# A change to a kernel

A Trainium2 kernel in raw Bass. Each change is traced through the code before it is run; then its result is given, and at the end why.

## The inputs

The reference program's inputs, by name, type and shape:

~~~text
x: float32 [4, 1024, 512]
cond_1024: float32 [4, 512]
L0_cond_ln_g: float32 [512]
L0_cond_ln_b: float32 [512]
L0_cond_Wg: float32 [512, 512]
L0_cond_bg: float32 [512]
L0_cond_Wb: float32 [512, 512]
L0_cond_bb: float32 [512]
L0_cond_Wqkv: float32 [1536, 512]
L0_cond_bqkv: float32 [1536]
L0_cond_Wp: float32 [512, 512]
L0_cond_bp: float32 [512]
L0_cond_W1: float32 [2048, 512]
L0_cond_b1: float32 [2048]
L0_cond_W2: float32 [512, 2048]
L0_cond_b2: float32 [512]
~~~

## The kernel

This version passes the check below. Parts that the changes do not touch are left out, as marked.

~~~python
from contextlib import ExitStack
import concourse.bass as bass
from concourse import mybir
ALU = mybir.AluOpType
ACT = mybir.ActivationFunctionType
AX = mybir.AxisListType
F32 = mybir.dt.float32
FR = mybir.dt.float32r
F16 = mybir.dt.float16
# ... lines 10 to 43 stand in the diff
    H = D // HD
    DC = D // 128
    NV = B * H
    NT = B * N // 128
    ITERS = NV // 4
    PAIRS = NT // 2
    LEAD = N // 256 + 1
    QW = N // 4
    ROOT = float(D) ** 0.5
    SLOTS = 8
    LAST_TILES = PAIRS - LEAD
    FIRST_OUTS = H // 4
    END = ITERS - FIRST_OUTS
# ... lines 57 to 59 left out
    v_d = nc.dram_tensor("v_scratch", [NV, 128, N // 128, HD], F32, kind="Internal").ap()
# ... lines 61 to 64 left out
    att_heads = att_d.rearrange("b (h d) (e n) -> (b h) e d n", d=HD, e=4)
# ... lines 66 to 68 left out
    qk_heads = qk_d.rearrange("w b (h d) n -> w (b h) d n", d=HD)
    qk_pairs = qk_d.rearrange("w b (c p) (t n) -> w b t p c n", p=128, n=256)
    v_tiles = v_d.rearrange("(b h) p t c -> b t p h c", b=B)
    with ExitStack() as ctx:
        def sb(name, shape, dt=F32):
            return ctx.enter_context(nc.sbuf_tensor(name, shape, dt))
        def sem(name):
            return ctx.enter_context(nc.semaphore(name))
        ps_st = ctx.enter_context(nc.psum_tensor("ps_st", [128, 3, 512], F32))
        ps_a = ctx.enter_context(nc.psum_tensor("ps_a", [128, 2, 512], F32))
        ps_o = ctx.enter_context(nc.psum_tensor("ps_o", [128, 512], F32))
        ps_s = ctx.enter_context(nc.psum_tensor("ps_s", [128, 512], F32))
        ps_w = ctx.enter_context(nc.psum_tensor("ps_w", [128, 512], F32))
# ... lines 82 to 95 left out
        p32 = sb("p32", [128, SLOTS, 1024])
        root_s = sb("root_s", [128, HD])
# ... lines 98 to 104 left out
        h_tile = sb("h_tile", [128, 2, D])
# ... lines 106 to 156 left out
        pv_done = sem("pv_done")
        pair_added = sem("pair_added")
        sum_done = sem("sum_done")
# ... lines 160 to 165 left out
        gq_in = sem("gq_in")
        ln_stat = sem("ln_stat")
        ln_pool = sem("ln_pool")
# ... lines 169 to 221 left out
        LATE_HIGH_STEP = {4: 0, 5: 1}
# ... lines 223 to 227 left out
        ONE = 1
# ... lines 229 to 231 left out
        def need(eng, semaphore, value):
            if not isinstance(value, int) or value > 0:
                eng.wait_ge(semaphore, value)
# ... lines 235 to 240 left out
        p_rows = p32[:].rearrange("p a (b n) -> p (a b) n", n=512)
# ... lines 242 to 255 left out
        def ring_items(k):
            if k < 4:
                return [(2 * k, 1, 8 + 2 * k), (2 * k + 1, 1, 9 + 2 * k)]
            items = {4: [(8, 2, 0), (9, 2, 1), (10, 1, 16)], 5: [(11, 2, 2), (12, 2, 3)],
                     6: [(13, 2, 4), (14, 2, 5)], 7: [(15, 2, 6), (16, 2, 7)]}
            return items[k]
        def ring_uses(i, s, k, last):
            uses = []
            for pos, ahead, item in ring_items(k):
                if last and s + ahead > 3:
                    continue
                gone = 2 if last and s == 2 and item == 16 else 0
                uses.append((i + (s + ahead) // 4, (s + ahead) % 4, item,
                             A_LEAD + 17 * (4 * i + s) + pos - gone, (A_LEAD + 17 * s + pos) % 2))
            return uses
        def evacuated(stages, step):
# ... lines 272 to 277 stand in the diff
        def bank_of(fill, lead):
            return LEAD_BANK[fill] if lead else ps_w[:]
        def qk_slot(fill, part, lead):
            if lead and fill > 3:
                return p32[:, fill - 2, part * 512:(part + 1) * 512].bitcast(FR)
            return qkT_s[:, fill % 2, part, :]
        FIN_BANK = [ps_st[:, 0, :], ps_st[:, 1, :], ps_st[:, 2, :], ps_a[:, 0, :], ps_a[:, 1, :], ps_w[:], ps_s[:], ps_o[:]]
# ... lines 285 to 287 left out
        def _(sp):
# ... lines 289 to 295 left out
            for slot, row in ((1, ln_g), (2, ln_b), (3, bg), (4, bb)):
                sp.dma_start(small4[slot], row.rearrange("(a d) -> a d", a=1).to_broadcast([4, D])
# ... lines 298 to 316 left out
            def at_tile(tiles, T):
                per = N // 128
                part = tiles[bass.ds(T // per, 1), bass.ds(T % per, 1)]
# ... lines 320 to 334 left out
            def wait_pairs(pairs):
                for s in range(2):
                    sp.wait_ge(qk_out[s], 64 * pairs + ONE)
                    sp.wait_ge(v_out[s], 16 * pairs + ONE)
# ... lines 339 to 353 left out
            def store_att(v, s):
                slot = s % 2
                sp.wait_ge(o_taken, v + 1)
                for e in range(4):
                    sp.dma_start(att_heads[bass.ds(v, 1), e].rearrange("v d n -> (v d) n"),
                                 o_stage[HD * e:HD * e + HD, slot, 0:QW]).then_inc(att_out[slot], 16)
            def store_sums(v, s):
                slot = s % 2
                sp.wait_ge(s_taken, v + 1)
                for e in range(4):
                    sp.dma_start(sum_t[HD * e:HD * e + HD, s, :], o_stage[HD * e:HD * e + 1, slot, QW:2 * QW]
                                 ).then_inc(att_out[slot], 16)
# ... lines 366 to 380 left out
            def load_residual(pair, a):
                sp.wait_ge(out_summed, 2 * pair + ONE)
# ... lines 383 to 388 left out
            def load_pre(t):
# ... lines 390 to 395 left out
                if t == 0:
                    sp.wait_ge(rcp_out, 16 * LAST + ONE)
# ... lines 398 to 405 left out
            def store_fin(v, s):
                slot = s % 2
                sp.wait_ge(end_normed, s + 1)
                for e in range(4):
                    sp.dma_start(fin_t[HD * s:HD * s + HD, e * QW:(e + 1) * QW], o_stage[HD * e:HD * e + HD, slot, 0:QW]
                                 ).then_inc(att_out[slot], 16)
# ... lines 412 to 426 left out
            for s in range(2):
                sp.wait_ge(qk_out[s], 64 * (LEAD - 1) + ONE)
# ... lines 429 to 437 left out
            for a in range(2):
                sp.wait_ge(v_out[a], 16 * (LEAD - 1) + ONE)
# ... lines 440 to 446 left out
            def iteration(i, tiles, norms, outs, first=False, last=False, gather=False):
                pair = i - FIRST_OUTS
                for s in range(4):
                    u = 4 * i + s
                    for k in range(8):
                        step = 8 * s + k
                        if step == 0:
# ... lines 454 to 458 left out
                            wait_pairs(i + LEAD if tiles else PAIRS)
# ... lines 460 to 482 left out
                        if last and step == 5:
                            sp.wait_ge(out_pool, 10 * pair + ONE)
# ... lines 485 to 489 left out
                        if outs and step == OUT_LOAD_STEP and not last:
                            sp.wait_ge(out_pool, 10 * pair + ONE)
                            load_gain(go_s, go_in, pair)
                            sp.wait_ge(rcp_out, 16 * i + ONE)
# ... lines 494 to 512 left out
            for half in range(2):
                sp.wait_ge(fin_normed, half + 1)
                for e in range(2):
                    sp.dma_start(fin_t[3 * HD:4 * HD, e * QW + half * 128:e * QW + half * 128 + 128],
                                 o_stage[HD * e:HD * e + HD, 1, half * 128:half * 128 + 128]).then_inc(fin_in[half], 16)
# ... lines 518 to 525 left out
        def _(pe):
            f_ident = ident[:]
            def split_product(dst, left, right, count=range(12)):
                for n in count:
                    c, (lp, rp) = n // 3, SPLIT[n % 3]
                    mm = pe.matmul(dst, left[:, lp, c, :], right[:, rp, c, :], start=(n == 0), stop=(n == 11))
                return mm
            pe.wait_ge(id_ready, 1)
            for c in range(len(chunks)):
# ... lines 535 to 541 left out
                for d in range(DC):
                    mm = pe.transpose(bank[:, d * 128:(d + 1) * 128], raw_slot[c % 8][:, d * 128:(d + 1) * 128], f_ident)
                mm.then_inc(w_turned, 1)
                if c == NG - 1:
                    pe.wait_ge(s_small, 80)
                    for d in range(DC):
                        mm = pe.transpose(ps_w[:, d * 4:d * 4 + 4], small4[0][:, d * 128:(d + 1) * 128], f_ident[0:4, 0:4])
                    mm.then_inc(cond_turned, 1)
                    pe.wait_ge(cond_ready, 1)
                    for m in range(2):
                        for d in range(DC):
                            mm = pe.matmul(ps_a[0:4, m, :], condT[:, d, :],
                                           modT[:, m * DC + d, :], start=(d == 0), stop=(d == DC - 1))
                    mm.then_inc(mod_ready, 1)
            def stage(pair, fill, part, lead=False, lo=0, hi=6):
                bank = bank_of(fill, lead)
                if part == 0 and lo == 0:
                    before = LEAD_BEFORE[fill] if lead else fill - 1
                    pe.wait_ge(tile_ev, 8 * pair + before + 1 + PAIR_BEFORE)
                if fill < 2:
                    pe.wait_ge(ln_pool, 8 * pair + 4 * fill + 4)
                    for d in range(DC):
                        mm = pe.transpose(bank[:, d * 128:(d + 1) * 128], h_tile[:, fill, d * 128:(d + 1) * 128], f_ident)
                    mm.then_inc(tile_mm, 1)
# ... lines 566 to 568 left out
                if fill < 6:
                    w, chunk = (fill - 2) // 2, 2 * (fill % 2) + part
                    for n in range(2 * lo, 2 * hi):
                        d, (lp, rp) = n // 3, SPLIT[n % 3]
                        mm = pe.matmul(bank[:, part * 256:(part + 1) * 256],
                                       wqkv_s[:, lp, w, d, chunk * 128:(chunk + 1) * 128], hT_s[:, rp, d, :],
                                       start=(n == 0), stop=(n == 11))
                else:
                    tokens = slice((fill - 6) * 128, (fill - 5) * 128)
                    mm = split_product(bank, hT_s[:, :, :, tokens], wqkv_s[:, :, 2], range(6 * part + lo, 6 * part + hi))
                if part == 1 and hi == 6:
                    mm.then_inc(tile_mm, 1)
            def out_part(pair, a, part, lo=0, hi=6):
                P = 2 * pair + a
                if part == 0 and lo == 0:
                    pe.wait_ge(out_lo, P + 1 + OUT_BEFORE)
                    pe.wait_ge(out_summed, P + ONE)
                mm = split_product(ps_w[:], oT_s[:, a], wp_s[:], range(6 * part + lo, 6 * part + hi))
                if part == 1 and hi == 6:
                    mm.then_inc(out_projected, 1)
            def a_item(g, s, item, m, parity):
                v = 4 * g + s
                need(pe, a_used, m - 1)
# ... lines 592 to 600 left out
            def turned_scores(g, s, k, e):
# ... lines 602 to 606 left out
                need(pe, exp_done, 64 * g + 16 * s + ST_AFTER[2 * k + e] + 1)
                pe.matmul(ps_st[:, ST_BANK[2 * k + e], :], k_stack[0:98, s, k * 128:(k + 1) * 128],
                          q_stack[0:98, s, e * 512:(e + 1) * 512], start=True, stop=True).then_inc(st_ready, 1)
            def weighted(g, s, k):
                v = 4 * g + s
                if k == 0:
                    pe.wait_ge(v_in[s], 16 * g + 16)
                    if isinstance(g, int) and (g, s) == (0, 0):
                        pe.wait_ge(tile_ev, 8 * LEAD + PAIR_BEFORE)
                    need(pe, o_taken, v)
                if k % 2 == 0:
                    pe.wait_ge(exp_done, 64 * g + 16 * s + 2 * k + 4)
                for e in range(4):
                    mm = pe.matmul(ps_o[HD * e:HD * e + HD, 0:QW], v_head[:, s, k, :], p32[:, k, e * QW:(e + 1) * QW],
                                   start=(k == 0), stop=(k == 7))
                if k % 2:
                    mm.then_inc(pv_done, 1)
            def pair_sums(g, s, j):
                v = 4 * g + s
                if j == 0:
# ... lines 627 to 633 stand in the diff
                v = 4 * g + s
                if j == 0:
                    pe.wait_ge(s_taken, v)
                for k in (2 * j, 2 * j + 1):
                    for e in range(4):
                        mm = pe.matmul(ps_s[HD * e:HD * e + HD, 0:QW], root_s[:], p32[:, k, e * QW:(e + 1) * QW],
                                       start=(k == 0), stop=(k == 7))
                mm.then_inc(sum_done, 1)
            def fin_part(n):
# ... lines 643 to 645 left out
                for m, (left, rp) in enumerate(((fin_high, 0), (fin_high, 1), (fin_low, 0))):
                    mm = pe.matmul(FIN_BANK[n], left[:, rows], wp_s[:, rp, DC - 1, :], start=False, stop=(m == 2))
                mm.then_inc(fin_projected, 1)
            def pre_part(t):
                pe.wait_ge(pre_low, t + 1)
                if t == 0:
                    pe.wait_ge(out_summed, 2 * END + ONE)
                else:
                    pe.wait_ge(pre_added, t)
                for n in range(9):
                    c, (lp, rp) = n // 3, SPLIT[n % 3]
                    mm = pe.matmul(ps_w[:], oT_s[:, t % 2, lp, c, :], wp_s[:, rp, c, :], start=(n == 0), stop=(n == 8))
                mm.then_inc(pre_projected, 1)
# ... lines 659 to 661 left out
            with pe.Fori(0, LEAD - 1) as p:
# ... lines 663 to 667 left out
            for step in range(LEAD_STEPS):
                for m in range(*LEAD_SPAN.get(step, (0, 0))):
# ... lines 670 to 675 left out
            def iteration(i, tiles, outs, first=False, last=False, turning=False):
                pair = i - FIRST_OUTS
                for s in range(4):
                    for k in range(8):
                        step = 8 * s + k
                        uses = ring_uses(i, s, k, last)
                        def project(at):
                            if last:
                                if at == "end" and step in LATE_MM_STEP:
                                    for part in range(2):
                                        out_part(pair, LATE_MM_STEP[step], part)
# ... lines 687 to 693 stand in the diff
                                    stage(i + LEAD, fill, part, lo=lo, hi=hi)
                                elif fill >= 8 and outs:
                                    if (fill, part, lo) == (8, 0, 0):
                                        pe.wait_ge(tile_ev, 8 * (i + LEAD + 1 if tiles else PAIRS) + PAIR_BEFORE)
                                    out_part(pair, fill - 8, part, lo=lo, hi=hi)
                        project("start")
# ... lines 700 to 702 left out
                        if last and (s, k) == (3, 7):
                            after = None
                        if after:
                            turned_scores(*after, 0)
                        project("mid")
                        for use in uses[1:2]:
# ... lines 709 to 729 stand in the diff
                                    slab_sums(i, s, j)
# ... lines 731 to 740 stand in the diff
            iteration(0, True, False, first=True)
            with pe.Fori(1, FIRST_OUTS) as i:
                iteration(i, True, False)
            with pe.Fori(FIRST_OUTS, LAST_TILES - 1) as i:
                iteration(i, True, True)
            iteration(LAST_TILES - 1, True, True)
            iteration(LAST_TILES, False, True, turning=True)
            with pe.Fori(LAST_TILES + 1, ITERS - 1) as i:
                iteration(i, False, True)
            iteration(ITERS - 1, False, True, last=True)
            for k in range(6, 8):
                weighted(ITERS - 1, 3, k)
# ... lines 753 to 767 left out
        def _(act):
# ... lines 769 to 782 left out
            def tile_high(pair, fill, lead=False):
# ... lines 784 to 790 left out
                act.wait_ge(qk_out[half], 64 * pair + (0 if lead else 32 * w) + ONE)
# ... lines 792 to 799 left out
            def take_out(v, s, end=False):
                act.wait_ge(pv_done, 4 * v + 4)
                if not (isinstance(v, int) and v < 2):
                    act.wait_ge(att_out[s % 2], ATT_LAST if end else 128 * (v // 2))
                nc.scalar.activation(o_stage[:, s % 2, 0:QW], ps_o[:, 0:QW], ACT.Copy).then_inc(o_taken, 1)
            def take_sums(v, s):
                act.wait_ge(sum_done, 4 * v + 4)
                nc.scalar.activation(o_stage[:, s % 2, QW:2 * QW], ps_s[:, 0:QW], ACT.Copy).then_inc(s_taken, 1)
            def pre_split(t):
                act.wait_ge(pre_normed, t + 1)
                if t < 2:
                    act.wait_ge(out_projected, 2 * LATE + t + 1 + OUT_BEFORE)
                else:
                    act.wait_ge(pre_projected, t - 1)
# ... lines 814 to 824 stand in the diff
                tile_high(0, a, lead=True)
            with act.Fori(0, LEAD - 1) as p:
                for fill in range(2, 6):
                    tile_high(p, fill, lead=True)
                for a in range(2):
# ... lines 830 to 832 left out
            def iteration(i, tiles, outs, first=False, last=False, turning=False):
                pair = i - FIRST_OUTS
                for step in range(32):
                    s, k = step // 8, step % 8
                    fill = TAKEN_AT.get(step) if tiles else None
                    if first and step == 2:
                        for half in range(2):
                            act.wait_ge(qk_out[half], 64 * LEAD + ONE)
                    if fill in (0, 1):
                        tile_high(i + LEAD, fill)
                    paired = tiles or (turning and s == 0)
                    exps(i, step, paired)
                    if k == 2 and not (first and s == 0):
                        take_out(4 * i + s - 1, (s + 3) % 4, end=last and s == 3)
                    if k == (6 if paired else 2) and not (first and s == 0):
# ... lines 848 to 854 stand in the diff
                        pre_split(PRE_HIGH_STEP[step])
            iteration(0, True, False, first=True)
            with act.Fori(1, FIRST_OUTS) as i:
                iteration(i, True, False)
            with act.Fori(FIRST_OUTS, LAST_TILES - 1) as i:
                iteration(i, True, True)
            iteration(LAST_TILES - 1, True, True)
            iteration(LAST_TILES, False, True, turning=True)
            with act.Fori(LAST_TILES + 1, ITERS - 1) as i:
                iteration(i, False, True)
            iteration(ITERS - 1, False, True, last=True)
            for half in range(2):
                act.wait_ge(fin_normed, half + 1)
                for e in range(2, 4):
                    nc.scalar.dma_start(fin_t[3 * HD:4 * HD, e * QW + half * 128:e * QW + half * 128 + 128],
                                        o_stage[HD * e:HD * e + HD, 1, half * 128:half * 128 + 128]).then_inc(fin_in[half], 16)
            for half in range(2):
                for slot in range(2):
                    act.wait_ge(att_out[slot], ATT_LAST + 64 * (1 - slot))
# ... lines 874 to 882 left out
        def _(dve):
            V = nc.vector
            V.memset(root_s[:], ROOT)
# ... lines 886 to 894 left out
            def tile_stats(pair, a):
                dve.wait_ge(x_in[a], 16 * pair + 16)
                need(dve, ln_pool, 8 * (pair - 1) + 4 * a + 4)
# ... lines 898 to 902 left out
            V.tensor_tensor(small4[0], ps_a[0:4, 0, :], small4[3], ALU.add).then_inc(gain_chain, 1)
            V.tensor_tensor(small4[4], ps_a[0:4, 1, :], small4[4], ALU.add).then_inc(gain_chain, 1)
# ... lines 905 to 908 left out
            V.tensor_tensor(small4[4], small4[4], small4[2], ALU.add).then_inc(gain_chain, 1)
# ... lines 910 to 918 left out
            def take(pair, fill, lead=False):
# ... lines 920 to 935 left out
                else:
                    a = fill - 6
                    dve.wait_ge(tile_mm, 8 * pair + fill + 1)
                    dve.wait_ge(v_out[a], 16 * pair + ONE)
                    V.tensor_tensor(v_parts[:, a, :, :], bank.rearrange("p (h d) -> p h d", h=H),
                                    bv_s[:].rearrange("p (h d) -> p h d", h=H), ALU.add).then_inc(tile_ev, 1)
            def recips(i):
                for half in range(2):
                    dve.wait_ge(att_out[half], 256 * (i + 1))
                dve.wait_ge(rcp_out, 16 * i + ONE)
                V.reciprocal(rcp_t[:], sum_t[:]).then_inc(rcp_done, 1)
            def out_sum(pair, a):
                P = 2 * pair + a
                dve.wait_ge(out_projected, P + 1 + OUT_BEFORE)
                dve.wait_ge(res_ready, P + 1)
                dve.wait_ge(out_pool, 10 * pair + ONE)
                V.tensor_tensor(h1_t[:, a, :], ps_w[:], res_t[:, a, :], ALU.add).then_inc(out_summed, 1)
            def out_stats(P, a):
                dve.wait_ge(out_summed, P + 1 + ONE)
                stats(h1_t[:, a, :], obn_t[:, a, :], omv_t[:, a, :], out_stat)
            def pre_sum(t):
# ... lines 957 to 959 left out
                V.tensor_tensor(acc[t], ps_w[:], acc[t], ALU.add).then_inc(pre_added, 1)
# ... lines 961 to 967 left out
            def last_norm():
                dve.wait_ge(pv_done, 4 * NV)
                dve.wait_ge(sum_done, 4 * NV)
                dve.wait_ge(att_out[1], ATT_LAST)
                for half in range(2):
                    cols = slice(half * 128, half * 128 + 128)
                    V.reciprocal(fin_rcp[:, cols], ps_s[:, cols]).then_inc(fin_chain, 1)
# ... lines 975 to 988 left out
            def fin_rows(n):
# ... lines 990 to 994 left out
                V.scalar_tensor_tensor(out=acc[t], in0=FIN_BANK[n], scalar=fin_std[:, n, 0:1], in1=gq_s[:, 0, :],
                                       op0=ALU.add, op1=ALU.mult).then_inc(fin_chain, 1)
                done = 6 + n - sum(m < n for m in ACT_TILES)
                dve.wait_ge(fin_chain, done)
                V.scalar_tensor_tensor(out=acc[t], in0=acc[t], scalar=fin_std[:, n, 1:2], in1=FIN_BANK[n],
                                       op0=ALU.mult, op1=ALU.add).then_inc(fin_y, 1)
# ... lines 1001 to 1003 left out
            def ring_row(g, s, m, parity):
                dve.wait_ge(a_ready, m + 1)
                need(dve, row_in[s % 2], 64 * g + 32 * (s // 2))
# ... lines 1007 to 1019 left out
            with dve.Fori(0, LEAD - 1) as p:
# ... lines 1021 to 1026 left out
            for step in range(LEAD_STEPS):
                for m in range(*LEAD_SPAN.get(step, (0, 0))):
# ... lines 1029 to 1031 left out
                    else:
                        ring_item(v, item, m, m % 2)
                    if (v, item) == (0, 15):
                        max_negated(0, 0, m)
                fill = evacuated(LEAD_STAGE, step)
                if fill is not None:
# ... lines 1038 to 1044 stand in the diff
                        step = 8 * s + k
                        uses = ring_uses(i, s, k, last)
                        def ring(some):
                            for g, sa, item, m, parity in some:
                                if item == 16:
                                    ring_row(g, sa, m, parity)
# ... lines 1051 to 1057 stand in the diff
                        ring(uses[:1])
                        if tiles and fill in (0, 1):
                            take(i + LEAD, fill)
                        ring(uses[1:])
                        if split and k == 3:
                            max_negated(*split, A_LEAD + 17 * (4 * i + s) + 7)
                        if tiles and fill in range(2, 8):
                            take(i + LEAD, fill)
                        if step == RECIP_STEP and not first:
                            recips(i - 1)
                        if outs:
                            for a in sums:
                                out_sum(pair, a)
                                if last:
                                    out_stats(2 * pair + a, a)
                        if last and step in PRE_ADD_STEP:
                            pre_sum(PRE_ADD_STEP[step])
                        if last and s > 0 and k == 4:
# ... lines 1076 to 1090 stand in the diff
            last_norm()
            for n in range(8):
                fin_stats(n)
                if n % 2 and n > 1:
                    fin_rows(n - 3)
                    fin_rows(n - 2)
# ... lines 1097 to 1099 left out
        def _(pool):
            G = nc.gpsimd
            for semaphore in start_at_one:
                pool.sem_inc(semaphore, ONE)
# ... lines 1104 to 1106 left out
            G.memset(minus_half[:], -0.5)
            G.memset(eps_s[:], EPS)
            G.memset(zero_s[:], 0.0)
            G.memset(ident[:], 0.0).then_inc(id_zero, 1)
            pool.wait_ge(id_zero, 1)
            G.affine_select(out=ident[:], in_=ident[:], compare_op=ALU.not_equal, fill=1.0, base=0,
                            pattern=[[-1, 128]], channel_multiplier=1).then_inc(id_ready, 1)
            pool.wait_ge(id_ready, 1)
            for a in range(2):
                G.dma_start(mark_d[a], ident[0:1, 0:16]).then_inc(y_out[a], 16)
            def power(mv, std, chain):
                G.tensor_tensor(std[:, 1:2], mv[:, 1:2], eps_s[:, 0:1], ALU.add)
                G.tensor_tensor(std[:, 0:1], zero_s[:, 0:1], mv[:, 0:1], ALU.subtract)
                pool.drain()
                G.tensor_tensor(std[:, 1:2], std[:, 1:2], minus_half[:, 0:1], ALU.pow).then_inc(chain, 1)
                pool.drain()
            def norm_scale(pair, a):
                pool.wait_ge(ln_stat, 2 * pair + a + 1)
                need(pool, tile_mm, 8 * (pair - 1) + a + 1)
                power(mv_t[:, a, :], std_t[:, a, :], ln_pool)
                G.tensor_scalar(h_tile[:, a, :], x_tile[:, a, :], std_t[:, a, 0:1], std_t[:, a, 1:2], ALU.add, ALU.mult
                                ).then_inc(ln_pool, 1)
            def norm_gain(pair, a):
# ... lines 1130 to 1132 left out
                G.tensor_tensor(h, h, gq_s[:, 0, :], ALU.mult).then_inc(ln_pool, 1)
                pool.wait_ge(ln_pool, 8 * pair + 4 * a + 3)
                G.tensor_tensor(h, h, gq_s[:, 1, :], ALU.add).then_inc(ln_pool, 1)
            def out_norm(pair, a):
                pool.wait_ge(att_in[a], 16 * pair + 16)
                pool.wait_ge(scale_in[a], 64 * pair + 64)
                G.tensor_tensor(att_t[:, a], att_t[:, a], scale_t[:, a], ALU.mult).then_inc(out_normed, 1)
            def out_low(pair, a):
                pool.wait_ge(out_hi, 2 * pair + a + 1)
                G.tensor_tensor(oT_s[:, a, 1], att_t[:, a], oT_s[:, a, 0].bitcast(F32), ALU.subtract).then_inc(out_lo, 1)
            def residual(pair, a):
                pool.wait_ge(res_in[a], 16 * pair + 16)
                G.tensor_tensor(res_t[:, a, :], res_t[:, a, :], bp_s[:], ALU.add).then_inc(res_ready, 1)
            def out_scale(pair, a, count, gains=None):
                pool.wait_ge(out_stat, 2 * pair + a + 1)
                pool.wait_ge(y_out[a], 16 * pair + 16)
                power(omv_t[:, a, :], ostd_t[:, a, :], out_pool)
                y = y_t[:, a, :]
                G.tensor_scalar(y, h1_t[:, a, :], ostd_t[:, a, 0:1], ostd_t[:, a, 1:2], ALU.add, ALU.mult
                                ).then_inc(out_pool, 1)
                pool.wait_ge(out_pool, count + 2)
                pool.wait_ge(go_in, 16 * pair + 16 if gains is None else gains)
                G.tensor_tensor(y, y, go_s[:, 0, :], ALU.mult).then_inc(out_pool, 1)
            def out_finish(pair, a, count):
                y = y_t[:, a, :]
                pool.wait_ge(out_pool, count + 3)
                G.tensor_tensor(y, y, go_s[:, 1, :], ALU.add).then_inc(out_pool, 1)
                pool.wait_ge(out_pool, count + 4)
                G.tensor_tensor(y, y, h1_t[:, a, :], ALU.add).then_inc(out_pool, 1)
                pool.wait_ge(out_pool, count + 5)
                G.dma_start(out_rows[bass.ds((2 * pair + a) * 128, 128), :], y).then_inc(y_out[a], 16)
            def acc_add(t):
                pool.wait_ge(acc_in[t // 4], 64)
                G.tensor_tensor(acc[t], acc[t], bp_s[:], ALU.add).then_inc(acc_ready, 1)
            def pre_norm(t):
                pool.wait_ge(pre_in[t % 2], 80 * (t // 2) + 80)
                rows = att_t[:, t % 2, 0:DC - 1]
                G.tensor_tensor(rows, rows, scale_t[:, t % 2, 0:DC - 1], ALU.mult).then_inc(pre_normed, 1)
            def pre_rest(t):
                pool.wait_ge(pre_high, t + 1)
                both = oT_s[:, t % 2, :, 0:DC - 1]
                G.tensor_tensor(both[:, 1], att_t[:, t % 2, 0:DC - 1], both[:, 0].bitcast(F32), ALU.subtract).then_inc(pre_low, 1)
            def last_iteration(i):
                count = 10 * LATE + ONE
                for step in range(32):
                    s, k = step // 8, step % 8
                    if step == 1:
                        finish_late(LATE - 1, 0)
                    if step == 3:
                        for a in range(2):
                            out_norm(LATE, a)
                    if step == 5:
                        for a in range(2):
                            out_low(LATE, a)
                    if step == 7:
                        finish_late(LATE - 1, 1)
                        for a in range(2):
                            residual(LATE, a)
                    if step == 11:
                        out_scale(LATE, 0, count)
# ... lines 1193 to 1196 left out
                    if step == 13:
                        out_finish(LATE, 0, count)
                    if step == 15:
                        out_scale(LATE, 1, count + 5)
                    if step == 17:
                        out_finish(LATE, 1, count + 5)
            def fin_power(m):
                pool.wait_ge(fin_stat, 2 * m + 2)
                both = slice(2 * m, 2 * m + 2)
                G.tensor_tensor(fin_std[:, both, 1], fin_mv[:, both, 1], eps_s[:], ALU.add)
                G.tensor_tensor(fin_std[:, both, 0], zero_s[:], fin_mv[:, both, 0], ALU.subtract)
                pool.drain()
                G.tensor_tensor(fin_std[:, both, 1], fin_std[:, both, 1], minus_half[:], ALU.pow).then_inc(fin_pow, 1)
            def fin_last(n, taken, count):
                t = FIN_ORDER[n]
                if n in ACT_TILES:
                    pool.wait_ge(fin_act, taken)
                    G.tensor_tensor(acc[t], acc[t], gq_s[:, 0, :], ALU.mult).then_inc(fin_pool, 1)
                    pool.wait_ge(fin_pool, count + 1)
                    G.tensor_tensor(acc[t], acc[t], fin_copy[ACT_TILES.index(n)], ALU.add).then_inc(fin_pool, 1)
                    pool.wait_ge(fin_pool, count + 2)
                else:
# ... lines 1219 to 1226 stand in the diff
            pool.wait_ge(bv_ready, 2)
            for a in range(2):
                norm(0, a)
            with pool.Fori(0, LEAD - 1) as p:
                for a in range(2):
# ... lines 1232 to 1234 left out
            def finish_late(pair, part):
                count = 10 * pair + 5 + ONE
                if part == 0:
                    out_scale(pair, 1, count)
                else:
                    out_finish(pair, 1, count)
            def iteration(i, tiles, norms, outs, first=False, late=True, gather=False):
                pair = i - FIRST_OUTS
                ahead = i + LEAD
                for step in range(32):
                    s, k = step // 8, step % 8
                    if k in PAIR_ADD_STEP and (tiles or (gather and s == 0 and k < 4)):
                        j = PAIR_ADD_STEP[k]
                        if j < 2:
# ... lines 1249 to 1274 stand in the diff
            iteration(FIRST_OUTS, True, True, True, late=False)
            with pool.Fori(FIRST_OUTS + 1, LAST_TILES - 1) as i:
                iteration(i, True, True, True)
            iteration(LAST_TILES - 1, True, False, True)
            iteration(LAST_TILES, False, False, True, gather=True)
            with pool.Fori(LAST_TILES + 1, ITERS - 1) as i:
                iteration(i, False, False, True)
# ... lines 1282 to 1305 left out
~~~

## The check

Each version is built for the chip and then run in the instruction-level simulator with its race detector on. The run must end, and the outputs must be finite and agree with the reference within bounds. A version can fail by a data race, a semaphore race, a deadlock, NaN or inf, wrong values, a read of memory that it has not written, or a refusal by the build. The simulator fills memory that was never written with NaN and refuses most reads of bytes that still belong to an earlier tile.

## Change 1, to the kernel above

~~~diff
--- before.py
+++ after.py
@@ -10,34 +10,52 @@
 BF16 = mybir.dt.bfloat16
 EPS = 1e-05
 SPLIT = [(0, 0), (0, 1), (1, 0)]
-PROJECTED = {(0, "start"): [(0, 0, 0, 6)], (1, "start"): [(1, 0, 0, 6)],
-             (2, "mid"): [(2, 0, 0, 6)], (2, "end"): [(2, 1, 0, 6)]}
-for _fill in range(3, 10):
-    PROJECTED[4 * _fill - 8, "end"] = [(_fill, 0, 0, 6)]
-    PROJECTED[4 * _fill - 6, "mid"] = [(_fill, 1, 0, 3)]
-    PROJECTED[4 * _fill - 6, "end"] = [(_fill, 1, 3, 6)]
-for _step in (4, 12, 20, 28):
-    _fill = _step // 4 + 2
-    PROJECTED[_step, "end"] = [(_fill, 0, 0, 3)]
-    PROJECTED[_step, "last"] = [(_fill, 0, 3, 6)]
-EVACUATED = {0: 0, 1: 1, 2: 3, 3: 7, 4: 11, 5: 15, 6: 19, 7: 23, 8: 27, 9: 31}
+PROJECTED = {(0, "start"): [(0, 0, 0, 6)], (0, "end"): [(1, 0, 0, 6)],
+             (2, "end"): [(2, 0, 0, 6)], (3, "mid"): [(2, 1, 0, 3)], (3, "end"): [(2, 1, 3, 6)]}
+for _fill in range(3, 9):
+    PROJECTED[4 * _fill - 7, "end"] = [(_fill, 0, 0, 4)]
+    PROJECTED[4 * _fill - 6, "mid"] = [(_fill, 0, 4, 6)]
+    PROJECTED[4 * _fill - 6, "end"] = [(_fill, 1, 0, 2)]
+    PROJECTED[4 * _fill - 5, "mid"] = [(_fill, 1, 2, 4)]
+    PROJECTED[4 * _fill - 5, "end"] = [(_fill, 1, 4, 6)]
+PROJECTED[29, "end"] = [(9, 0, 0, 6)]
+PROJECTED[30, "mid"] = [(9, 1, 0, 3)]
+PROJECTED[30, "end"] = [(9, 1, 3, 6)]
+EVACUATED = {0: 0, 1: 1, 2: 4, 3: 8, 4: 12, 5: 16, 6: 20, 7: 24, 8: 28, 9: 31}
+PROJECTED_SHORT = {}
+for _fill in (8, 9):
+    PROJECTED_SHORT[4 * _fill - 8, "end"] = [(_fill, 0, 0, 6)]
+    PROJECTED_SHORT[4 * _fill - 6, "mid"] = [(_fill, 1, 0, 3)]
+    PROJECTED_SHORT[4 * _fill - 6, "end"] = [(_fill, 1, 3, 6)]
+PROJECTED_SHORT[28, "end"] = [(9, 0, 0, 3)]
+PROJECTED_SHORT[28, "last"] = [(9, 0, 3, 6)]
+EVACUATED_SHORT = {8: 27, 9: 31}
 LN_STEP = {5: 0, 7: 1}
-OUT_STATS_STEP = {28: 0, 31: 1}
-PAIR_ADD_STEP = {0: 2, 2: 3, 4: 0, 6: 1}
-LATE_STEP = {1: 0, 3: 1}
-NORM_SCALE_STEP = {7: 0, 11: 1}
-NORM_GAIN_STEP = {9: 0, 13: 1}
-RESIDUAL_STEP = {15: 0, 16: 1}
-OUT_NORM_STEP = {18: 0, 19: 1}
-OUT_LOW_STEP = {21: 0, 23: 1}
-OUT_SCALE_STEP = {29: 0}
-OUT_FINISH_STEP = {31: 0}
-V_STORE_STEP = {21: 0, 25: 1}
+OUT_STATS_STEP = {29: 0}
+OUT_STATS_LATE = 2
+OUT_STATS_SHORT = {28: 0, 31: 1}
+PAIR_ADD_STEP = {1: 2, 2: 3, 5: 0, 6: 1}
+OUT_SCALE_STEP = {31: 0}
+OUT_FINISH_LATE = {3: 0, 11: 1}
+OUT_SCALE_LATE = {7: 1}
+RESIDUAL_STEP = {12: 0, 24: 1}
+NORM_SCALE_STEP = {15: 0, 16: 1}
+NORM_GAIN_STEP = {19: 0, 28: 1}
+OUT_NORM_STEP = {20: 0, 24: 1}
+OUT_LOW_STEP = {23: 0, 27: 1}
+OUT_HIGH_STEP = {22: 0, 25: 1}
+LATE_SHORT = {1: 0, 3: 1}
+RESIDUAL_SHORT = {15: 0, 16: 1}
+OUT_NORM_SHORT = {18: 0, 19: 1}
+OUT_LOW_SHORT = {21: 0, 23: 1}
+OUT_SCALE_SHORT = {29: 0}
+OUT_FINISH_SHORT = {31: 0}
+OUT_HIGH_SHORT = {19: 0, 21: 1}
+V_STORE_STEP = {22: 0, 26: 1}
 RECIP_STEP = 9
 RECIP_STORE_STEP = 10
 RESIDUAL_LOAD_STEP = 1
 OUT_LOAD_STEP = 14
-OUT_HIGH_STEP = {19: 0, 21: 1}
 def conditioned_attention(nc, x, cond, ln_g, ln_b, Wg, bg, Wb, bb, Wqkv, bqkv, Wp, bp, out):
     B, N, D = x.shape
     HD = 32
@@ -272,6 +290,8 @@
             stage = stages.get(step - 1)
             return stage[0] if stage and (stage[1] == 1 or stage[0] < 2) else None
         TAKEN_AT = {step: fill for fill, step in EVACUATED.items()}
+        TAKEN_SHORT = {step: fill for fill, step in EVACUATED_SHORT.items()}
+        SUM_SLOT = [2, 3, 6, 7]
         W_BANK = [ps_st[:, 0, :], ps_st[:, 1, :], ps_st[:, 2, :], ps_s[:]]
         LEAD_BANK = W_BANK + [ps_st[:, 0, :], ps_st[:, 1, :], ps_w[:], ps_o[:]]
         LEAD_BEFORE = [4 - 8, 5 - 8, 2 - 8, 3 - 8, 0, 1, 6 - 8, 7 - 8]
@@ -627,7 +647,7 @@
                     need(pe, s_taken, v)
                 pe.wait_ge(pair_added, 16 * g + 4 * s + j + 1)
                 for e in range(4):
-                    mm = pe.matmul(ps_s[HD * e:HD * e + HD, 0:QW], root_s[:], p32[:, 2 * j + 1, e * QW:(e + 1) * QW],
+                    mm = pe.matmul(ps_s[HD * e:HD * e + HD, 0:QW], root_s[:], p32[:, SUM_SLOT[j], e * QW:(e + 1) * QW],
                                    start=(j == 0), stop=(j == 3))
                 mm.then_inc(sum_done, 1)
             def slab_sums(g, s, j):
@@ -687,7 +707,7 @@
                                 if at == "end" and step in PRE_MM_STEP:
                                     pre_part(PRE_MM_STEP[step])
                                 return
-                            for fill, part, lo, hi in PROJECTED.get((step, at), ()):
+                            for fill, part, lo, hi in (PROJECTED if tiles else PROJECTED_SHORT).get((step, at), ()):
                                 if fill < 8 and tiles:
                                     if fill == 0 and outs:
                                         pe.wait_ge(out_summed, 2 * pair + ONE)
@@ -709,21 +729,28 @@
                             a_item(*use)
                         if after:
                             turned_scores(*after, 1)
-                        if last:
+                        if last or tiles:
                             for use in uses[2:]:
                                 a_item(*use)
                         before = (i - (s == 0), (s - 1) % 4)
-                        if k % 2:
-                            behind = not (first and s == 0)
-                            paired = tiles or (turning and s == 0 and k < 7)
-                            if paired and k == 7:
-                                pair_sums(i, s, 0)
-                            elif paired and behind:
-                                pair_sums(*before, (k + 1) // 2)
+                        behind = not (first and s == 0)
+                        finishing = turning and s == 0
+                        if k == 0 and behind and (tiles or finishing):
+                            for j in (0, 1):
+                                pair_sums(*before, j)
+                            for j in range(4, 8):
+                                weighted(*before, j)
+                        if k == 4 and behind and (tiles or finishing):
+                            for j in (2, 3):
+                                pair_sums(*before, j)
+                        if k == 4 and tiles:
+                            for j in range(4):
+                                weighted(i, s, j)
+                        if k % 2 and not tiles:
                             for j in (k - 3, k - 2):
                                 if j >= 0:
                                     weighted(i, s, j)
-                                elif behind:
+                                elif not finishing:
                                     weighted(*before, j + 8)
                             if turning and s == 0 and k == 7:
                                 for j in (0, 1):
@@ -731,10 +758,10 @@
                             elif turning and s == 1 and k == 1:
                                 for j in (2, 3):
                                     slab_sums(*before, j)
-                            elif not paired:
+                            elif not finishing:
                                 slab_sums(*(before if k == 1 else (i, s)), (k - 3) // 2 % 4)
                         project("end")
-                        if not last:
+                        if not last and not tiles:
                             for use in uses[2:]:
                                 a_item(*use)
                         project("last")
@@ -814,11 +841,12 @@
                 nc.scalar.activation(oT_s[:, t % 2, 0, 0:DC - 1], att_t[:, t % 2, 0:DC - 1], ACT.Copy).then_inc(pre_high, 1)
             def exps(i, step, paired):
                 n, k = 64 * i + 2 * step, step % 8
-                freed = 16 * i + 4 * (step // 8) + k // 2 - 3
+                j = 2 * (k // 4) + k % 2 if paired else k // 2
+                freed = 16 * i + 4 * (step // 8) + j - 3
                 for e in range(2):
                     act.wait_ge(st_ready, n + e + 1)
                     if e == 0:
-                        need(act, pair_added if paired and k % 2 == 0 else sum_done, freed)
+                        need(act, pair_added if paired and k not in SUM_SLOT else sum_done, freed)
                     nc.scalar.activation(p32[:, k, e * 512:(e + 1) * 512], ps_st[:, ST_BANK[2 * k + e], :], ACT.Exp
                                          ).then_inc(exp_done, 1)
             for a in range(2):
@@ -848,7 +876,7 @@
                         take_sums(4 * i + s - 1, (s + 3) % 4)
                     if fill in (2, 3, 4, 5):
                         tile_high(i + LEAD, fill)
-                    highs = LATE_HIGH_STEP if last else OUT_HIGH_STEP
+                    highs = LATE_HIGH_STEP if last else OUT_HIGH_STEP if tiles else OUT_HIGH_SHORT
                     if outs and step in highs:
                         out_high(pair, highs[step])
                     if last and step in PRE_HIGH_STEP:
@@ -1038,7 +1066,7 @@
                     take(LEAD - 1, fill, lead=True)
                 if step in (2, 5):
                     tile_stats(LEAD, step // 3)
-            def iteration(i, tiles, norms, outs, first=False, last=False):
+            def iteration(i, tiles, norms, outs, first=False, last=False, late=True, closing=False):
                 pair = i - FIRST_OUTS
                 for s in range(4):
                     for k in range(8):
@@ -1051,7 +1079,7 @@
                                 else:
                                     ring_item(sa, item, m, parity)
                         split = None if last and s == 3 else (i + (s + 1) // 4, (s + 1) % 4)
-                        fill = TAKEN_AT.get(step)
+                        fill = (TAKEN_AT if tiles else TAKEN_SHORT).get(step)
                         sums = [fill - 8] if fill in (8, 9) else []
                         if last:
                             sums = [LATE_SUM_STEP[step]] if step in LATE_SUM_STEP else []
@@ -1076,15 +1104,19 @@
                             end_norm(4 * i + s - 1, s - 1)
                         if norms and step in LN_STEP:
                             tile_stats(i + LEAD + 1, LN_STEP[step])
-                        if outs and step in OUT_STATS_STEP and not last:
-                            a = OUT_STATS_STEP[step]
+                        if outs and tiles and late and step == OUT_STATS_LATE:
+                            out_stats(2 * pair - 1, 1)
+                        stats_at = OUT_STATS_SHORT if not tiles or closing else OUT_STATS_STEP
+                        if outs and step in stats_at and not last:
+                            a = stats_at[step]
                             out_stats(2 * pair + a, a)
             iteration(0, True, True, False, first=True)
             with dve.Fori(1, FIRST_OUTS) as i:
                 iteration(i, True, True, False)
-            with dve.Fori(FIRST_OUTS, LAST_TILES - 1) as i:
+            iteration(FIRST_OUTS, True, True, True, late=False)
+            with dve.Fori(FIRST_OUTS + 1, LAST_TILES - 1) as i:
                 iteration(i, True, True, True)
-            iteration(LAST_TILES - 1, True, False, True)
+            iteration(LAST_TILES - 1, True, False, True, closing=True)
             with dve.Fori(LAST_TILES, ITERS - 1) as i:
                 iteration(i, False, False, True)
             iteration(ITERS - 1, False, False, True, last=True)
@@ -1219,8 +1251,9 @@
                     pool.wait_ge(fin_y, taken)
                 G.tensor_tensor(acc[t], acc[t], gq_s[:, 1, :], ALU.add).then_inc(fin_ready, 1)
             def pair_add(g, s, j):
-                pool.wait_ge(pv_done, 16 * g + 4 * s + j + 1)
-                G.tensor_tensor(p32[:, 2 * j + 1, :], p32[:, 2 * j, :], p32[:, 2 * j + 1, :], ALU.add).then_inc(pair_added, 1)
+                slot = SUM_SLOT[j]
+                pool.wait_ge(pv_done, 16 * g + 4 * s + 2 * (j // 2) + 2)
+                G.tensor_tensor(p32[:, slot, :], p32[:, slot - 2, :], p32[:, slot, :], ALU.add).then_inc(pair_added, 1)
             def norm(pair, a):
                 norm_scale(pair, a)
                 norm_gain(pair, a)
@@ -1249,26 +1282,35 @@
                             pair_add(i, s, j)
                         elif not (first and s == 0):
                             pair_add(i - (s == 0), (s - 1) % 4, j)
-                    if outs and late and step in LATE_STEP:
-                        finish_late(pair - 1, LATE_STEP[step])
+                    if outs and late and tiles:
+                        if step in OUT_FINISH_LATE:
+                            a = OUT_FINISH_LATE[step]
+                            out_finish(pair - 1, a, 10 * pair - 10 + 5 * a + ONE)
+                        if step in OUT_SCALE_LATE:
+                            finish_late(pair - 1, 0)
+                    if outs and not tiles:
+                        if gather and step == 0:
+                            out_finish(pair - 1, 0, 10 * pair - 10 + ONE)
+                        if step in LATE_SHORT:
+                            finish_late(pair - 1, LATE_SHORT[step])
+                    if outs and tiles and step in OUT_LOW_STEP:
+                        out_low(pair, OUT_LOW_STEP[step])
                     if norms and step in NORM_SCALE_STEP:
                         norm_scale(ahead + 1, NORM_SCALE_STEP[step])
                     if norms and step in NORM_GAIN_STEP:
                         norm_gain(ahead + 1, NORM_GAIN_STEP[step])
                     if gather and step in ACC_ADD_STEP:
                         acc_add(ACC_ADD_STEP[step])
-                    if outs and step in RESIDUAL_STEP:
-                        residual(pair, RESIDUAL_STEP[step])
-                    if outs and step in OUT_NORM_STEP:
-                        out_norm(pair, OUT_NORM_STEP[step])
-                    if outs and step in OUT_LOW_STEP:
-                        out_low(pair, OUT_LOW_STEP[step])
-                    if outs and step in OUT_SCALE_STEP:
-                        a = OUT_SCALE_STEP[step]
-                        out_scale(pair, a, 10 * pair + 5 * a + ONE)
-                    if outs and step in OUT_FINISH_STEP:
-                        a = OUT_FINISH_STEP[step]
-                        out_finish(pair, a, 10 * pair + 5 * a + ONE)
+                    if outs and step in (RESIDUAL_STEP if tiles else RESIDUAL_SHORT):
+                        residual(pair, (RESIDUAL_STEP if tiles else RESIDUAL_SHORT)[step])
+                    if outs and step in (OUT_NORM_STEP if tiles else OUT_NORM_SHORT):
+                        out_norm(pair, (OUT_NORM_STEP if tiles else OUT_NORM_SHORT)[step])
+                    if outs and not tiles and step in OUT_LOW_SHORT:
+                        out_low(pair, OUT_LOW_SHORT[step])
+                    if outs and step in (OUT_SCALE_STEP if tiles else OUT_SCALE_SHORT):
+                        out_scale(pair, 0, 10 * pair + ONE)
+                    if outs and not tiles and step in OUT_FINISH_SHORT:
+                        out_finish(pair, 0, 10 * pair + ONE)
             iteration(0, True, True, False, first=True)
             with pool.Fori(1, FIRST_OUTS) as i:
                 iteration(i, True, True, False)
~~~

### Trace

**Step 1. Hunks in order.**
- Tables: `PROJECTED`/`EVACUATED` are respaced and `_SHORT` copies serve iterations without tiles. The Pool, DVE and ACT step tables move; `PAIR_ADD_STEP` becomes {1:2, 2:3, 5:0, 6:1}.
- `SUM_SLOT = [2, 3, 6, 7]` and `TAKEN_SHORT` are new.
- PE: `pair_sums` reads `p32` slot `SUM_SLOT[j]`; `project` picks a table; `uses[2:]` moves earlier when `tiles`; `weighted` and `pair_sums` are batched at k = 0 and k = 4 (`ps_o`, `ps_s`, `pv_done`, `sum_done`).
- ACT: `exps` has new free conditions; highs pick a table.
- DVE: `late`, `closing`, the `out_stats` timing, and an unrolled `FIRST_OUTS`.
- Pool: `pair_add` uses the new slots and wait; `iteration` is reordered (`out_pool`, `ln_pool`, `out_lo`, `res_ready`).

**Step 2. Pair slots.** `pair_add` writes `p32[:, slot, :]` from `slot - 2`: 0+2→2, 1+3→3, 4+6→6, 5+7→7. It waits `pv_done` ≥ 16g+4s+2 for j = 0, 1 and +4 for j = 2, 3. `weighted` increments `pv_done` on odd k, so +2 means slabs 0..3 are read and +4 means 4..7 are. The in-place write follows the PE reads.

**Step 3. Does ACT overwrite a slab too soon?** In `exps`, `j = 2 * (k // 4) + k % 2` gives 0,1,0,1,2,3,2,3 for k = 0..7. `freed` is 16i+4(s-1)+j+1. Slabs 0, 1, 4, 5 wait on `pair_added`, whose add is their last reader; slabs 2, 3, 6, 7 wait on `sum_done`, whose matmul is theirs. Both counters go up in j order, so `need(act, pair_added if paired and k not in SUM_SLOT else sum_done, freed)` closes this.

**Step 4. Does the k = 0 / k = 4 batching form a cycle?** Middle head s: Pool adds pairs 0, 1 at its k = 5, 6, after PE's k = 4 `weighted(i, s, 0..3)`. PE at the next k = 0 sums them, then runs `weighted` 4..7, needing step 7's exponentials. ACT's step 7 needed the preceding head's fourth sum, issued at PE k = 4. Pool k = 1, 2 adds pairs 2, 3; PE k = 4 sums them; ACT k = 6 runs `take_sums`, which the next k = 0 `need(pe, s_taken, v)` wants. `take_out` at k = 2 precedes PE's k = 4 `weighted` with k = 0. No cycle appears in the printed waits; part of `turned_scores` is left out.

**Step 5. Projection order.** Fill 1 at (0,"end") waits for fill 0 in `tile_ev`; ACT's `tile_high` and DVE's `take` at step 0 come before anything needing PE's later work. Fill 2 ends at PE step 3 and is taken at 4; fill 7 ends at 23 and is taken at 24; fill 8 spans 25 to 27 and is taken at 28; fill 9 spans 29 to 30 and is taken at 31. The n ranges 0-8, 8-12, then 12-16, 16-20, 20-24 cover each quarter or half once: for fill < 6 each part has its own range 0..12, so lo/hi 0-4, 4-6 and 0-2, 2-4, 4-6 cover 0..12 twice, once per part. For fills ≥ 6, `6*part+lo` covers 0..12 once. This holds.

**Step 6. `out_pool` order.** `out_scale(pair, 0)` at step 31 gives +1, +2, +3. The next iteration's step 3 gives +4, +5; step 7 gives +6..+8; step 11 gives +9, +10. The waits `count + 2` to `count + 5` stay in that order. `out_sum` at step 28 waits 10·pair+ONE, reached at step 11. At the hand-over, `gather and step == 0` finishes half 0 before `LATE_SHORT` step 1, and `closing=True` gives DVE both statistics by step 31. Counts agree.

**Step 7. `ln_pool` order.** The old tables were scale {7:0, 11:1} and gain {9:0, 13:1}: scale 0, gain 0, scale 1, gain 1. The new ones are `NORM_SCALE_STEP = {15: 0, 16: 1}` and `NORM_GAIN_STEP = {19: 0, 28: 1}`: scale 0, scale 1, gain 0, gain 1. Is the counter still a name for the right instruction?

Let p = ahead+1 and let `ln_pool` stand at 8p. `norm_scale(p, 0)` adds two (`power` and the `tensor_scalar`): 8p+2. `norm_scale(p, 1)` adds two: 8p+4. Gain 0 then issues `G.tensor_tensor(h, h, gq_s[:, 0, :], ALU.mult).then_inc(ln_pool, 1)`, which will make 8p+5. The next line is `pool.wait_ge(ln_pool, 8 * pair + 4 * a + 3)`, which is 8p+3 for a = 0. The scale of half 1 can meet that wait without the multiply having completed. The add that follows, `G.tensor_tensor(h, h, gq_s[:, 1, :], ALU.add)`, reads and writes the same `h`.

**Step 8. Does anything else order multiply and add?** Between them stands only that wait; no `pool.drain()`. The drains in `power` belong to the scale, before the multiply. The left-out three lines precede the multiply's printed statement, so they cannot separate the two. The Trainium skill's GPSIMD page says completion gates whatever waits on the semaphore and does not hold back the next Pool instruction. Its example of stale data crosses cores, whereas this elementwise pair keeps each core on its own partitions; so silicon may well give right numbers. The kernel nevertheless puts a wait between every printed dependent Pool pair (`fin_pool, count + 1`, `out_pool, count + 3`) or a drain, which fits a detector that does not take Pool issue order as completion.

For a = 1 the wait is 8p+7, reached only by its own multiply.

**Step 9. The PE consumer.** `pe.wait_ge(ln_pool, 8 * pair + 4 * fill + 4)` for fill 0 is 8p+4. That used to mean gain 0's add had finished; now scale 1 meets it, with gain 0's two writes to `h_tile[:, 0]` still to come. PE reads that tile at (0,"start") of the next iteration. Later Pool increments that PE has waited on, such as `pair_added` at Pool steps 25 and 26, put the read late in time but do not carry the gain instructions' own completion. `tile_stats` has the same weakened threshold for a = 0, over `mv_t`, whose reader is the scale; that one remains covered.

**Step 10. Remaining hand-overs.** Residual at 12 and 24, `out_norm` at 20 and 24, highs at 22 and 25, lows at 23 and 27 keep producer before consumer, and fill 9 at 29 finds `out_lo` for half 1. The V stores at 22 and 26 follow the takes at 20 and 24. In the `turning` iteration, `finishing` skips `weighted(*before, …)` at k = 1 because k = 0 ran it.

**Step 11. Weighing.** The slab pairing, batching and `out_pool` chain close. The `ln_pool` renumbering does not: from iteration 0, which has `norms` on, gain 0's add is no longer held behind its multiply, and PE's wait no longer names that add. No cycle was found, and all increments of `ln_pool` come from Pool. The forecast is a data race on `h_tile[:, 0]`, met first between the two Pool instructions at step 19. The remaining chance of a pass lies in the detector accepting Pool's own order.

Verdict before the run: it fails with a data race (chance of passing: 12 in 100).

### Result

The version failed with a data race.

~~~text
RaceCondition: Single-core race (core 0)
READ(h_tile) without proper synchronization with prior op WRITE(h_tile) which is Pool instruction #101, but this READ is only synchronized with Pool instructions through #97.
Prior Instruction I-13054 :  PL TensorTensor wait:S[gq_in]>=112 out=[dt.float32@h_tile_set:[[1024, 128], [1, 512]]] in=[dt.float32@h_tile_set:[[1024, 128], [1, 512]], dt.float32@gq_s_set:[[1024, 128], [1, 512]]] op=AluOpType.mult  update:S[ln_pool]++1
Current Instruction I-13056 :  PL TensorTensor wait:S[ln_pool]>=51 out=[dt.float32@h_tile_set:[[1024, 128], [1, 512]]] in=[dt.float32@h_tile_set:[[1024, 128], [1, 512]], dt.float32@gq_s_set+512:[[1024, 128], [1, 512]]] op=AluOpType.add  update:S[ln_pool]++1
~~~

## Trying a fix

Steps 7 and 9 found this. `ln_pool` >= 51 is 8 * 6 + 3, the add of half 0 in pair 6; instruction #101 is its multiply, while synchronization reaches only #97. The repair must restore scale 0, gain 0, scale 1, gain 1, so every printed threshold names its instruction again.

~~~diff
--- before.py
+++ after.py
@@ -41,5 +41,5 @@
 RESIDUAL_STEP = {12: 0, 24: 1}
 NORM_SCALE_STEP = {15: 0, 16: 1}
-NORM_GAIN_STEP = {19: 0, 28: 1}
+NORM_GAIN_STEP = {15: 0, 28: 1}
 OUT_NORM_STEP = {20: 0, 24: 1}
 OUT_LOW_STEP = {23: 0, 27: 1}
~~~

At step 15 the body issues scale 0 and then gain 0, giving 8p+4; scale 1 at 16 gives 8p+6 and gain 1 at 28 gives 8p+8. The multiply alone now supplies 8p+3, and PE's 8p+4 names the add. The gain wait comes earlier than in the failing version but later than the old step 9. Left-out SP waits on the late gain 1 may still hide a deadlock, and other moved work was never reached. Chance of passing: 66 in 100.

The patched version passed the check.

The pass confirms that gain 0 issued before scale 1 removes the reported race; the patched version was not run on a chip. The patch cures the fault, since the multiply again makes the count its add waits for. It gives up the change's later place for gain 0, step 19. `NORM_SCALE_STEP = {15: 0, 20: 1}` would restore the same order and keep gain 0 at step 19; it was not run. So the order need not be restored by moving gain 0, and "must restore" is also too strong: wait values recounted for the new order would name the right instructions too. The message reports the fault of step 7 only, not PE's read of step 9. The deadlock the forecast feared over left-out SP waits did not occur.

## Why change 1 failed

The rule comes from the message: the detector does not take program order on Pool as ordering a read after a write. Between them there must be a drain, or a wait that cannot be met before the write has completed. `norm_gain`'s constants assume scale 0, gain 0, scale 1, gain 1. The passing kernel's tables, with scales at steps 7 and 11 and gains at 9 and 13, kept that order and so protected these lines.

Chip harm is not settled. Multiply and add cover the same 128 partitions, so each core rereads only its own; the Trainium skill's GPSIMD page reports stale reads across cores.

The trace in hindsight. The forecast was right, and step 7 decided it with the cause the message names; step 8 adds that no drain stood between the pair. Step 5 is false in "then 12-16, 16-20, 20-24": for fills 3 to 5 the part 1 ranges are `range(2 * lo, 2 * hi)`, that is 0-4, 4-8, 8-12, and for fills 6 and 7 they are 6-8, 8-10, 10-12, so n stays below 12.

Step 9 is right that scale 1 meets PE's wait for 8p+4; in the patched version gain 0's add makes that count again. Its claim that the `pair_added` increments of Pool steps 25 and 26 "do not carry the gain instructions' own completion" does not fit the message, which counts Pool instructions in order ("through #97"): PE waits for those increments at its step 28, and they come from Pool instructions after gain 0's add. By that count PE's read is already ordered after gain 0's add, so the weakened threshold alone would not make it a race in this check.

The pass also settles the doubts closed in steps 2 to 6 and 10, for the simulator's check. Step 4 left part of `turned_scores` open.

To carry over. When a step table moves calls that share one counter, recount the counter in the new issue order and check that each fixed wait value, on the same engine and on its consumers, still cannot be reached before the instruction it was written for has completed, unless another wait or a drain already orders the two.
